# A change to a kernel

A Trainium2 kernel in Tile. Each change is traced through the code before it is run; then its result is given, and at the end why.

## The inputs

The reference program's inputs, by name, type and shape:

~~~text
x: float32 [4, 512, 512]
ctx_512: float32 [4, 512, 128]
g_xattn: float32 [2]
g_ffn: float32 [2]
L0_xattn_Wq: float32 [128, 128]
L0_xattn_Wk: float32 [128, 128]
L0_xattn_gamma_raw: float32 []
L0_ffn_w_gate: float32 [2048, 512]
L0_ffn_w_up: float32 [2048, 512]
L0_ffn_w_down: float32 [512, 2048]
L1_xattn_Wq: float32 [2048, 512]
L1_xattn_w_kc_q: float32 [16, 128, 384]
L1_xattn_w_kc_kv: float32 [16, 128, 128]
L1_xattn_W_qr: float32 [16, 384, 64]
L1_xattn_W_kr: float32 [16, 128, 64]
L1_xattn_Wo: float32 [512, 2048]
L1_ffn_w_norm: float32 [512]
L1_ffn_w_gv: float32 [4096, 512]
L1_ffn_w_out: float32 [512, 2048]
~~~

## The kernel

This version passes the check below.

~~~python
import math
from contextlib import ExitStack
import concourse.bass as bass
import concourse.tile as tile
from concourse import mybir
from concourse.masks import make_identity
from concourse._compat import with_exitstack
F32 = mybir.dt.float32
BF = mybir.dt.bfloat16
AF = mybir.ActivationFunctionType
ALU = mybir.AluOpType
AX = mybir.AxisListType
P = 128
B, S, D = 4, 512, 512
NT = S // P
NC = D // P
FF = 2048
NF = FF // P
DC = 128
NH = 16
DQ = 384
TOPK = max(1, int(S * 0.3))
SIM_SCALE = 1.0 / (math.sqrt(32.0) * 4.0)
EPS = 1e-5
MAGIC = 12582912.0
GONE = -3.0e38
F8 = mybir.dt.float8e4
@with_exitstack
def flamingo_kernel(
    ctx: ExitStack,
    tc: tile.TileContext,
    x, cx, cxT, g_x, g_f, gamma_raw,
    wq0T, wk0T, gateT, upT, downT,
    wqh, wkcq, wkckv, wqr, wkr, woT,
    w_norm, gvT, outT,
    had, cosq, sinq, cosk, sink,
    out,
):
    nc = tc.nc
    const = ctx.enter_context(tc.tile_pool(name="const", bufs=1))
    small = ctx.enter_context(tc.tile_pool(name="small", bufs=4))
    xp = ctx.enter_context(tc.tile_pool(name="xp", bufs=8))
    dram = ctx.enter_context(tc.tile_pool(name="dram", bufs=1, space=bass.MemoryType.DRAM))
    bp = ctx.enter_context(tc.tile_pool(name="bg", bufs=1))
    hp = ctx.enter_context(tc.tile_pool(name="heads", bufs=2))
    wp = ctx.enter_context(tc.tile_pool(name="attn", bufs=2))
    ps = ctx.enter_context(tc.tile_pool(name="ps", bufs=4, space=bass.MemoryType.PSUM))
    pst = ctx.enter_context(tc.tile_pool(name="pst", bufs=2, space=bass.MemoryType.PSUM))
    psb = ctx.enter_context(tc.tile_pool(name="psb", bufs=2, space=bass.MemoryType.PSUM))
    def mm_ps(name):
        return ps.tile([P, 512], F32, tag="mm", name=name)
    def tr_ps(name):
        return pst.tile([P, 4, P], F32, tag="tr", name=name)
    alone = [True]
    turn_of = {"tr": 0, "big": 0, "front": 0}
    def mine(kind, every):
        turn_of[kind] += 1
        return not alone[0] or turn_of[kind] % every == 0
    def bg_ps(name):
        return psb.tile([P, 512], F32, tag="bg", name=name)
    def gate_ps(name):
        return mm_ps(name) if alone[0] else bg_ps(name)
    def bg_tr(name, dt=F32):
        if mine("tr", 4):
            return psb.tile([P, 4, P], dt, tag="bg", name=name)
        return pst.tile([P, 4, P], dt, tag="tr", name=name)
    def two_k(tag, bufs, name):
        return bp.tile([P, 512], F32, tag=tag, name=name, bufs=bufs)
    def front_t(name):
        if mine("front", 2):
            return two_k("front", 3, name)
        return wp.tile([P, 512], F32, tag="pp", name=name, bufs=7)
    def gate_t(name):
        if alone[0]:
            return wp.tile([P, 512], F32, tag="ro", name=name, bufs=7)
        return two_k("gate", 2, name)
    def back_t(name):
        return two_k("back", 2, name)
    def big(name):
        turn_of["big"] += 1
        if not alone[0] or turn_of["big"] % 5 in (1, 3, 0):
            return bp.tile([P, FF], F32, tag="big", name=name, bufs=3)
        t = wp.tile([P, NT, S], F32, tag="pT", name=name)
        return t.rearrange("p j s -> p (j s)")
    ident = const.tile([P, P], F32, tag="ident", name="ident")
    make_identity(nc, ident)
    identb = const.tile([P, P], BF, tag="identb", name="identb")
    nc.vector.tensor_copy(identb, ident)
    ones = const.tile([P, P], F32, tag="ones", name="ones")
    nc.vector.memset(ones, 1.0)
    magic = const.tile([P, 2], F32, tag="magic", name="magic")
    nc.vector.memset(magic[:, 0:1], MAGIC)
    nc.vector.memset(magic[:, 1:2], -MAGIC)
    had_sb = const.tile([P, P], F32, tag="had", name="had_sb")
    nc.scalar.dma_start(had_sb, had)
    wqk = const.tile([P, 2, DC], F32, tag="wqk", name="wqk")
    nc.scalar.dma_start(wqk[:, 0, :], wq0T)
    nc.scalar.dma_start(wqk[:, 1, :], wk0T)
    cos_q = const.tile([P, 3, S], F32, tag="cosq", name="cos_q")
    sin_q = const.tile([P, 3, S], F32, tag="sinq", name="sin_q")
    gx_raw = const.tile([P, 5], F32, tag="graw", name="gx_raw")
    nc.scalar.dma_start(gx_raw[:, 0:2], g_x.partition_broadcast(P))
    nc.scalar.dma_start(gx_raw[:, 2:4], g_f.partition_broadcast(P))
    nc.scalar.dma_start(gx_raw[:, 4:5], gamma_raw.partition_broadcast(P))
    gt = const.tile([P, 4], F32, tag="gt", name="gt")
    nc.scalar.activation(gt, gx_raw[:, 0:4], AF.Tanh)
    tgx0, tgx1, tgf0, tgf1 = (gt[:, i : i + 1] for i in range(4))
    gam = const.tile([P, 1], F32, tag="gam", name="gam")
    nc.scalar.activation(gam, gx_raw[:, 4:5], AF.Sigmoid)
    c_keep = const.tile([P, 1], F32, tag="ck", name="c_keep")
    nc.vector.tensor_scalar(c_keep, gam, -1.0, 1.0, ALU.mult, ALU.add)
    nc.vector.tensor_tensor(c_keep, c_keep, tgx0, ALU.mult)
    c_new = const.tile([P, 1], F32, tag="cn", name="c_new")
    nc.vector.tensor_scalar(c_new, gam, 0.5, tgx0, ALU.mult, ALU.mult)
    def drain(gen):
        try:
            while True:
                next(gen)
        except StopIteration as e:
            return e.value
    def rsqrt_cols(v, n, name):
        w = small.tile([P, n], F32, tag="rs_w", name=f"w_{name}")
        r = small.tile([P, n], F32, tag="rs_r", name=f"r_{name}")
        t = small.tile([P, n], F32, tag="rs_t", name=f"t_{name}")
        nc.vector.tensor_scalar(w, v, EPS, None, ALU.add)
        nc.scalar.activation(t, w, AF.Sqrt)
        nc.vector.reciprocal(r, t)
        nc.vector.tensor_tensor(t, r, r, ALU.mult)
        nc.vector.tensor_tensor(t, t, w, ALU.mult)
        nc.vector.tensor_scalar(t, t, -0.5, 1.5, ALU.mult, ALU.add)
        nc.vector.tensor_tensor(r, r, t, ALU.mult)
        return r
    def ln_stats(tiles, name):
        k = len(tiles)
        st = small.tile([P, k, 6], F32, tag=f"ln_st{k}", name=f"st_{name}")
        mv = small.tile([P, k, 2], F32, tag=f"ln_mv{k}", name=f"mv_{name}")
        for j, t in enumerate(tiles):
            nc.vector.bn_stats(st[:, j, :], t)
            nc.vector.bn_aggr(mv[:, j, :], st[:, j, :])
        return mv, rsqrt_cols(mv[:, :, 1], k, name)
    def ln_tile(dst, src, j, mv, r):
        nc.vector.tensor_scalar(
            dst, src, mv[:, j, 0:1], r[:, j : j + 1], ALU.subtract, ALU.mult
        )
    def scales(amax, mul, name):
        m = small.tile([P, 1], F32, tag="as_m", name=f"m_{name}")
        nc.vector.tensor_scalar(m, amax, mul, EPS, ALU.mult, ALU.max)
        sc = small.tile([P, 1], F32, tag="as_s", name=f"s_{name}")
        nc.vector.reciprocal(sc, m)
        nc.vector.tensor_scalar(sc, sc, 127.0, mul, ALU.mult, ALU.mult)
        return m, sc
    def turned(src, dst, n, name):
        for k in range(n):
            pt = bg_tr(f"ptq_{name}_{k}", BF)
            for c in range(4):
                nc.tensor.transpose(pt[:, c, :], src[:, (4 * k + c) * P : (4 * k + c + 1) * P], identb)
            nc.scalar.copy(dst[:, 4 * k : 4 * k + 4, :], pt)
    def unmagic(dst, src):
        if alone[0]:
            nc.scalar.activation(dst, src, AF.Identity, bias=magic[:, 1:2])
        else:
            nc.vector.tensor_scalar(dst, src, MAGIC, None, ALU.subtract)
    marks = {}
    def ternary(specs, names, hold):
        found = []
        def piece(src, inner, i, name):
            t = big(f"{name}{i}")
            marks["load"] = nc.sync.dma_start(
                t if inner == 1 else t.rearrange("p (c o) -> p c o", c=inner), src(i)
            )
            return t
        for (src, inner, n, dst, count), name in zip(specs, names):
            acc = small.tile([P, n], F32, tag=f"wacc{n}", name=f"acc_{name}")
            held = []
            for i in range(n):
                t = piece(src, inner, i, f"sa_{name}")
                held.append(t)
                junk = bp.tile([P, FF], BF, tag="q", name=f"ja_{name}{i}") if hold else t
                nc.scalar.activation(junk, t, AF.Abs, accum_out=acc[:, i : i + 1])
                yield 4.0
            tot = small.tile([P, 1], F32, tag="wtot", name=f"tot_{name}")
            nc.vector.tensor_reduce(tot, acc, AX.X, ALU.add)
            pt = bg_ps(f"pt_{name}")
            marks["sum"] = nc.tensor.matmul(pt[:, 0:1], ones, tot, start=True, stop=True)
            sc = const.tile([P, 1], F32, tag=f"ws_{name}", name=f"ws_{name}")
            nc.vector.tensor_scalar(sc, pt[:, 0:1], 1.0 / count, EPS, ALU.mult, ALU.max)
            inv = const.tile([P, 1], F32, tag=f"wi_{name}", name=f"wi_{name}")
            nc.vector.reciprocal(inv, sc)
            found.append(sc)
            for i in range(n):
                t = held[i] if hold else piece(src, inner, i, f"sb_{name}")
                nc.scalar.activation(t, t, AF.Identity, scale=inv, bias=magic[:, 0:1])
                marks["sign"] = nc.scalar.activation(
                    dst(i), t, AF.Sign, bias=magic[:, 1:2], saturate=False
                )
                yield 4.0
        return found
    def feed_weights(first, name):
        wa = bp.tile([P, NC, 2 * FF], F8, tag="wa", name=f"wa_{name}")
        wd = bp.tile([P, NF, D], F8, tag="wd", name=f"wd_{name}")
        down = (downT if first else outT).rearrange("(t c p) o -> t p c o", p=P, c=4)
        last = (
            lambda i: down[i], 4, NF // 4,
            lambda i: wd[:, 4 * i : 4 * i + 4, :].rearrange("p c o -> p (c o)"), FF * D,
        )
        if first:
            rows = lambda w: (lambda i: w[i * P : (i + 1) * P, :])
            specs = [
                (rows(gateT), 1, NC, lambda i: wa[:, i, FF:], FF * D),
                (rows(upT), 1, NC, lambda i: wa[:, i, :FF], FF * D),
                last,
            ]
            sg, su, sd = yield from ternary(specs, [f"{name}g", f"{name}u", f"{name}d"], True)
        else:
            part = lambda i: slice((i % 2) * FF, (i % 2 + 1) * FF)
            specs = [
                (
                    lambda i: gvT[(i // 2) * P : (i // 2 + 1) * P, part(i)], 1, 2 * NC,
                    lambda i: wa[:, i // 2, part(i)], 2 * FF * D,
                ),
                last,
            ]
            sg, sd = yield from ternary(specs, [f"{name}v", f"{name}d"], False)
            su = sg
        gd = const.tile([P, 1], F32, tag=f"gd_{name}", name=f"gd_{name}")
        nc.vector.tensor_tensor(gd, sd, tgf0 if first else tgf1, ALU.mult)
        return wa, wd, sg, su, gd
    def woven(*gens):
        live = list(gens)
        while live:
            for gen in list(live):
                try:
                    yield next(gen)
                except StopIteration:
                    live.remove(gen)
    def gated(u, zq, wa, dg, y):
        for o in range(4):
            pg = gate_ps(f"pg_{u}_{o}")
            pu = gate_ps(f"pu_{u}_{o}")
            for pw, at in ((pg, FF + o * 512), (pu, o * 512)):
                for c in range(NC):
                    nc.tensor.matmul(
                        pw, zq[:, c, :], wa[:, c, at : at + 512],
                        start=(c == 0), stop=(c == NC - 1),
                    )
            sg = gate_t(f"sg_{u}_{o}")
            nc.scalar.activation(sg, pg, AF.Silu, scale=dg)
            nc.vector.tensor_tensor(y[:, o * 512 : (o + 1) * 512], sg, pu, ALU.mult)
            yield 0.9
    reached = []
    def tiles(name, ready, wa, back, spread):
        def gate(j):
            zq, dg, du = ready[j]
            y = big(f"ya_{name}_{j}")
            return gated(f"{name}_{j}", zq, wa, dg, y), back(j, y, du)
        def go(gen, parts):
            for _ in range(parts):
                next(gen, None)
        if not alone[0]:
            last = iter(())
            for j in range(NT):
                if j == 2:
                    reached.append(name)
                front, behind = gate(j)
                yield from woven(front, last)
                last = behind
            yield from last
            return
        front, cur = gate(0)
        drain(front)
        last = None
        for j in range(NT):
            front, after = gate(j + 1) if j + 1 < NT else (iter(()), None)
            for k in range(8 if spread else 4):
                if spread:
                    go(cur, 1)
                if k % 2 == 0 or not spread:
                    go(front, 1)
                yield 0.0
            if spread:
                if last:
                    go(last, 4)
                go(cur, 4)
            else:
                go(cur, 4)
            if last:
                drain(last)
            last, cur = cur, after
        drain(last)
        yield 0.0
    def projected(u, z, mul, wd, gd, last):
        parts = 4 if alone[0] and last else 1
        amax = small.tile([P, 1], F32, tag="amax", name=f"amaxh_{u}")
        width = FF // parts
        part = lambda t, k: t[:, k * width : (k + 1) * width]
        if parts > 1:
            am = small.tile([P, parts], F32, tag="amp", name=f"amp_{u}", bufs=1)
            for k in range(parts):
                nc.vector.tensor_reduce(
                    am[:, k : k + 1], part(z, k), AX.X, ALU.max, apply_absolute_value=True
                )
            nc.vector.tensor_reduce(amax, am, AX.X, ALU.max)
        else:
            nc.vector.tensor_reduce(amax, z, AX.X, ALU.max, apply_absolute_value=True)
        yield 2.3
        m, sc = scales(amax, mul, f"h{u}")
        q = bp.tile([P, FF], BF, tag="q", name=f"q_{u}")
        if parts == 1:
            nc.vector.tensor_scalar(z, z, sc, MAGIC, ALU.mult, ALU.add)
            yield 1.9
            unmagic(q, z)
            yield 1.3
        else:
            for k in range(parts):
                nc.vector.tensor_scalar(part(z, k), part(z, k), sc, MAGIC, ALU.mult, ALU.add)
                unmagic(part(q, k), part(z, k))
            yield 1.6
            yield 1.6
        zT = bp.tile([P, NF, P], BF, tag="zT", name=f"zT_{u}")
        turned(q, zT, 4, f"h{u}")
        col = small.tile([P, 1], F32, tag="cols", name=f"col_{u}")
        nc.vector.tensor_scalar(col, m, 1.0 / 127.0, gd, ALU.mult, ALU.mult)
        yield 0.4
        pd = bg_ps(f"pd_{u}")
        for c in range(NF):
            nc.tensor.matmul(
                pd, zT[:, c, :], wd[:, c, :], start=(c == 0), stop=(c == NF - 1)
            )
        return pd, col
    xs = {}
    FILL = 800
    def adjacency(b):
        cT = front_t(f"cT_{b}")
        nc.sync.dma_start(cT, cxT[:, b * S : (b + 1) * S])
        proj = []
        for i in range(2):
            pq = bg_ps(f"pq_{b}_{i}")
            nc.tensor.matmul(pq, wqk[:, i, :], cT, start=True, stop=True)
            t = bp.tile([P, S], F32, tag=f"qk{i}", name=f"qk{i}_{b}")
            nc.scalar.copy(t, pq)
            proj.append(t)
        qT, kT = proj
        if alone[0]:
            adj = hp.tile([P, NT, S], F32, tag="hT", name=f"adj_{b}", bufs=1)
        else:
            adj = big(f"adj_{b}").rearrange("p (j s) -> p j s", j=NT)
        rounds = (TOPK + 7) // 8
        at = (TOPK - 1) % 8
        for two in range(0, NT, 2):
            if two == (0 if alone[0] else NT - 2):
                for k in range(NT):
                    t = xp.tile([P, D], F32, tag="x", name=f"x{b}_{k}")
                    nc.sync.dma_start(t, x[(b * NT + k) * P : (b * NT + k + 1) * P, :])
                    xs[b, k] = t
            pair = range(two, two + 2)
            sims, works, m8 = {}, {}, {}
            for j in pair:
                i = f"{b}_{j}"
                psim = bg_ps(f"psim_{i}")
                nc.tensor.matmul(psim, qT[:, j * P : (j + 1) * P], kT, start=True, stop=True)
                sims[j] = gate_t(f"sim_{i}")
                nc.scalar.activation(sims[j], psim, AF.Copy, scale=SIM_SCALE)
                works[j] = back_t(f"work_{i}")
            cur = dict(sims)
            for r in range(rounds):
                with tc.high_priority(offset=-FILL):
                    for j in pair:
                        m8[j] = small.tile([P, 8], F32, tag="m8", name=f"m8_{b}_{j}_{r}")
                        nc.vector.max(m8[j], cur[j])
                yield 1.3
                with tc.high_priority(offset=-FILL):
                    if r < rounds - 1:
                        for j in pair:
                            nc.vector.match_replace(works[j], m8[j], cur[j], GONE)
                            cur[j] = works[j]
                yield 1.4
            for j in pair:
                sg = front_t(f"sig_{b}_{j}")
                nc.scalar.activation(sg, sims[j], AF.Sigmoid)
                nc.vector.scalar_tensor_tensor(
                    adj[:, j, :], sims[j], m8[j][:, at : at + 1], sg, ALU.is_ge, ALU.mult
                )
        mv, r = ln_stats([xs[b, j] for j in range(NT)], f"a{b}")
        kr = small.tile([P, NT], F32, tag="ckr", name=f"ckr_{b}")
        nc.vector.tensor_scalar(kr, r, c_keep, None, ALU.mult)
        km = small.tile([P, NT], F32, tag="ckm", name=f"ckm_{b}")
        nc.vector.scalar_tensor_tensor(km, mv[:, :, 0], -1.0, kr, ALU.mult, ALU.mult)
        nc.vector.tensor_scalar(kr, kr, 1.0, None, ALU.add)
        yield 5.0
        for j in range(NT):
            i = f"{b}_{j}"
            pt = gate_ps(f"padj_{i}").rearrange("p (k q) -> p k q", k=NT)
            for k in range(NT):
                nc.tensor.transpose(pt[:, k, :], adj[:, k, j * P : (j + 1) * P], ident)
            if alone[0]:
                nc.scalar.activation(
                    xs[b, j], xs[b, j], AF.Identity, bias=km[:, j : j + 1], scale=kr[:, j : j + 1]
                )
            else:
                nc.vector.tensor_scalar(
                    xs[b, j], xs[b, j], kr[:, j : j + 1], km[:, j : j + 1], ALU.mult, ALU.add
                )
            sym = front_t(f"sym_{i}")
            nc.vector.tensor_tensor(sym, adj[:, j, :], pt.rearrange("p k q -> p (k q)"), ALU.add)
            nc.vector.scalar_tensor_tensor(
                xs[b, j], sym, c_new, xs[b, j], ALU.mult, ALU.add
            )
            yield 2.0
    def butterfly(src, dst, pat, parts):
        s4 = src.rearrange(pat, t=2, **parts)
        d4 = dst.rearrange(pat, t=2, **parts)
        return (
            (d4[:, :, 0, :], s4[:, :, 0, :], s4[:, :, 1, :], ALU.add),
            (d4[:, :, 1, :], s4[:, :, 0, :], s4[:, :, 1, :], ALU.subtract),
        )
    def feed0(b, w):
        wa, wd, s_gate, s_up, gd = w
        quick = alone[0]
        if not quick:
            mv, r = ln_stats([xs[b, j] for j in range(NT)], f"f{b}")
            yield 4.5
        ready = []
        for j in range(NT):
            u = f"f{b}_{j}"
            n = front_t(f"n_{u}")
            h = front_t(f"h_{u}")
            if quick:
                mv, r = ln_stats([xs[b, j]], f"f{b}_{j}")
                ln_tile(n, xs[b, j], 0, mv, r)
            else:
                ln_tile(n, xs[b, j], j, mv, r)
            for src, dst, g in ((n, h, 2), (h, n, 1)):
                for args in butterfly(src, dst, "p (g t q) -> p g t q", {"g": g}):
                    (nc.vector if quick else nc.gpsimd).tensor_tensor(*args)
            pt = bg_tr(f"pn_{u}")
            for c in range(NC):
                nc.tensor.transpose(pt[:, c, :], n[:, c * P : (c + 1) * P], ident)
            hT_ = front_t(f"hT_{u}")
            nc.scalar.copy(hT_, pt.rearrange("p c q -> p (c q)"))
            pz = bg_ps(f"pza_{u}")
            for c in range(NC):
                cols = slice(c * P, (c + 1) * P)
                nc.tensor.matmul(pz[:, cols], hT_[:, cols], had_sb, start=True, stop=True)
            amax = small.tile([P, 1], F32, tag="amax", name=f"amaxa_{u}")
            nc.vector.tensor_reduce(amax, pz, AX.X, ALU.max, apply_absolute_value=True)
            yield 1.2
            m, sc = scales(amax, 1.0 / math.sqrt(D), f"a{u}")
            dg = small.tile([P, 1], F32, tag="dg", name=f"dg_{u}", bufs=6)
            nc.vector.tensor_scalar(dg, m, 1.0 / 127.0, s_gate, ALU.mult, ALU.mult)
            du = small.tile([P, 1], F32, tag="du", name=f"du_{u}", bufs=6)
            nc.vector.tensor_scalar(du, m, 1.0 / 127.0, s_up, ALU.mult, ALU.mult)
            nc.vector.tensor_scalar(h, pz, sc, MAGIC, ALU.mult, ALU.add)
            q = bp.tile([P, D], BF, tag="qa", name=f"qa_{u}")
            unmagic(q, h)
            zq = bp.tile([P, NC, P], BF, tag="zq", name=f"zq_{u}", bufs=4)
            turned(q, zq, 1, f"a{u}")
            ready.append((zq, dg, du))
            yield 2.0
        def back(j, ya, du):
            u = f"f{b}_{j}"
            yb = big(f"yb_{u}")
            for src, dst, g in ((ya, yb, 8), (yb, ya, 4), (ya, yb, 2), (yb, ya, 1)):
                for args in butterfly(src, dst, "p (g t q) -> p g t q", {"g": g}):
                    nc.vector.tensor_tensor(*args)
                    yield 1.3
            for k in range(4):
                pt = bg_tr(f"ph_{u}_{k}")
                for c in range(4):
                    at = (4 * k + c) * P
                    nc.tensor.transpose(pt[:, c, :], ya[:, at : at + P], ident)
                hT_ = back_t(f"yT_{u}_{k}")
                nc.scalar.copy(hT_, pt.rearrange("p c q -> p (c q)"))
                pz = bg_ps(f"pzh_{u}_{k}")
                for c in range(4):
                    cols = slice(c * P, (c + 1) * P)
                    nc.tensor.matmul(pz[:, cols], hT_[:, cols], had_sb, start=True, stop=True)
                nc.scalar.activation(
                    yb[:, k * 512 : (k + 1) * 512], pz, AF.Copy, scale=1.0 / math.sqrt(FF)
                )
                yield 0.3
            pd, col = yield from projected(u, yb, du, wd, gd, j == NT - 1)
            nc.vector.scalar_tensor_tensor(xs[b, j], pd, col, xs[b, j], ALU.mult, ALU.add)
            yield 0.8
        yield from tiles(f"f{b}", ready, wa, back, True)
    def feed1(b, w, wn):
        wa, wd, s_gv, _, gd = w
        xr = []
        for j in range(NT):
            if (b, j) in spilled:
                t = xp.tile([P, D], F32, tag="x", name=f"xr{b}_{j}")
                nc.sync.dma_start(t, spilled[b, j])
            else:
                t = xs[b, j]
            xr.append(t)
        mv, r = ln_stats(xr, f"g{b}")
        v = small.tile([P, NT], F32, tag="rms_v", name=f"rv_{b}")
        nc.vector.tensor_tensor(v, r, r, ALU.mult)
        nc.vector.tensor_tensor(v, v, mv[:, :, 1], ALU.mult)
        rr = rsqrt_cols(v, NT, f"rms{b}")
        quick = alone[0]
        if quick:
            cols = small.tile([P, 4, NT], F32, tag="g_cols", name=f"gc_{b}", bufs=1)
            ca, cc, ka, kc = (cols[:, k, :] for k in range(4))
            nc.vector.tensor_tensor(ca, r, rr, ALU.mult)
            nc.vector.scalar_tensor_tensor(cc, mv[:, :, 0], -1.0, ca, ALU.mult, ALU.mult)
        yield 5.5
        ready = []
        for j in range(NT):
            u = f"g{b}_{j}"
            n = front_t(f"n_{u}")
            if quick:
                nc.scalar.activation(
                    n, xr[j], AF.Identity, bias=cc[:, j : j + 1], scale=ca[:, j : j + 1]
                )
                nc.vector.tensor_tensor(n, n, wn, ALU.mult)
            else:
                ln_tile(n, xr[j], j, mv, r)
                nc.vector.scalar_tensor_tensor(xr[j], n, tgf1, xr[j], ALU.mult, ALU.add)
                nc.vector.scalar_tensor_tensor(n, n, rr[:, j : j + 1], wn, ALU.mult, ALU.mult)
            amax = small.tile([P, 1], F32, tag="amax", name=f"amaxg_{u}")
            nc.vector.tensor_reduce(amax, n, AX.X, ALU.max, apply_absolute_value=True)
            yield 2.7
            m, sc = scales(amax, 1.0, f"g{u}")
            du = small.tile([P, 1], F32, tag="du", name=f"du_{u}", bufs=6)
            nc.vector.tensor_scalar(du, m, 1.0 / 127.0, s_gv, ALU.mult, ALU.mult)
            nc.vector.tensor_scalar(n, n, sc, MAGIC, ALU.mult, ALU.add)
            q = bp.tile([P, D], BF, tag="qa", name=f"qa_{u}")
            unmagic(q, n)
            zq = bp.tile([P, NC, P], BF, tag="zq", name=f"zq_{u}", bufs=4)
            turned(q, zq, 1, f"g{u}")
            ready.append((zq, du, du))
            yield 1.8
        if quick:
            nc.vector.tensor_scalar(ka, r, tgf1, None, ALU.mult)
            nc.vector.tensor_tensor(kc, ka, mv[:, :, 0], ALU.mult)
            nc.vector.tensor_scalar(ka, ka, 1.0, None, ALU.add)
        def back(j, y, du):
            u = f"g{b}_{j}"
            if quick:
                nc.vector.tensor_scalar(
                    xr[j], xr[j], ka[:, j : j + 1], kc[:, j : j + 1], ALU.mult, ALU.subtract
                )
            pd, col = yield from projected(u, y, du, wd, gd, j == NT - 1)
            res = back_t(f"res_{u}")
            nc.vector.scalar_tensor_tensor(res, pd, col, xr[j], ALU.mult, ALU.add)
            i = b * NT + j
            nc.sync.dma_start(out[i * P : (i + 1) * P, :], res)
            yield 0.8
        yield from tiles(f"g{b}", ready, wa, back, False)
    NG = NH // 2
    kv, hT = {}, {}
    om_d, kr_d = {}, {}
    spilled = {}
    def ahead():
        cos_k = wp.tile([P, NT, DC], F32, tag="rs", name="cos_k", bufs=3)
        nc.gpsimd.dma_start(cos_k, cosk)
        sin_k = wp.tile([P, NT, DC], F32, tag="rs", name="sin_k", bufs=3)
        nc.gpsimd.dma_start(sin_k, sink)
        kvT = []
        hf = DC // 2
        for b in range(B):
            cb = wp.tile([P, NT, DC], F32, tag="qh", name=f"cb_{b}")
            nc.gpsimd.dma_start(cb, cx[b * S : (b + 1) * S, :].rearrange("(j p) d -> p j d", p=P))
            t = const.tile([P, NT, DC], F32, tag=f"kv{b}", name=f"kv_{b}")
            nc.gpsimd.tensor_tensor(t, cb, cos_k, ALU.mult)
            rt = wp.tile([P, NT, DC], F32, tag="rs", name=f"rt_{b}", bufs=3)
            nc.gpsimd.tensor_tensor(rt[:, :, :hf], cb[:, :, hf:], sin_k[:, :, :hf], ALU.mult)
            nc.gpsimd.tensor_tensor(rt[:, :, hf:], cb[:, :, :hf], sin_k[:, :, hf:], ALU.mult)
            nc.gpsimd.tensor_tensor(t, t, rt, ALU.add)
            kv[b] = t
        yield
        for h in range(NH):
            wv = hp.tile([P, DC], F32, tag="wk", name=f"wv_{h}", bufs=3)
            nc.sync.dma_start(wv, wkckv[h])
            wo = wp.tile([P, D], F32, tag="rs", name=f"wo_{h}", bufs=3)
            nc.sync.dma_start(wo, woT[h])
            po = mm_ps(f"pO_{h}")
            nc.tensor.matmul(po, wv, wo, start=True, stop=True)
            om = wp.tile([P, D], F32, tag="cxo", name=f"oms_{h}", bufs=3)
            nc.scalar.copy(om, po)
            d = dram.tile([P, D], F32, tag=f"om{h}", name=f"omd_{h}")
            nc.gpsimd.dma_start(d, om)
            om_d[h] = d
            yield
        for b in range(B):
            pt = tr_ps(f"pkv_{b}")
            for j in range(NT):
                nc.tensor.transpose(pt[:, j, :], kv[b][:, j, :], ident)
            tT = two_k("gate", 2, f"kvT_{b}") if b < 2 else hp.tile([P, S], F32, tag="om", name=f"kvT_{b}")
            nc.scalar.copy(tT, pt.rearrange("p j q -> p (j q)"))
            kvT.append(tT)
            yield
        for g in range(NG):
            wk = hp.tile([P, P], F32, tag="wk", name=f"wk_{g}", bufs=3)
            nc.sync.dma_start(wk, wkr[g])
            for b in range(B):
                pk = mm_ps(f"pk_{b}_{g}")
                nc.tensor.matmul(pk, wk, kvT[b], start=True, stop=True)
                k = wp.tile([P, S], F32, tag="cxo", name=f"krs_{b}_{g}", bufs=3)
                nc.scalar.copy(k, pk)
                d = dram.tile([P, S], F32, tag=f"kr{b}_{g}", name=f"krd_{b}_{g}")
                nc.gpsimd.dma_start(d, k)
                kr_d[b, g] = d
                yield
    def hidden_T(b):
        mv, r = ln_stats([xs[b, j] for j in range(NT)], f"q{b}")
        t = hp.tile([P, NC, S], F32, tag="hT", name=f"hT_{b}", bufs=1)
        for j in range(NT):
            n = wp.tile([P, D], F32, tag="pp", name=f"nq_{b}_{j}", bufs=7)
            ln_tile(n, xs[b, j], j, mv, r)
            pt = tr_ps(f"phT_{b}_{j}")
            for c in range(NC):
                nc.tensor.transpose(pt[:, c, :], n[:, c * P : (c + 1) * P], ident)
            nc.scalar.copy(t[:, :, j * P : (j + 1) * P], pt)
        hT[b] = t
    def query_weights(b, g):
        u = f"{b}_{g}"
        wqs = []
        for i in range(2):
            wq = hp.tile([P, NC, P], F32, tag="wq", name=f"wq_{u}_{i}")
            nc.sync.dma_start(wq, wqh[2 * g + i])
            wqs.append(wq)
        wc = hp.tile([P, 6 * P], F32, tag="wc", name=f"wc_{u}", bufs=1)
        nc.sync.dma_start(wc, wkcq[g])
        wr = hp.tile([P, 3 * P], F32, tag="wr", name=f"wr_{u}", bufs=1)
        nc.sync.dma_start(wr, wqr[g])
        return wqs, wc, wr
    def out_weights(b, g):
        oms = []
        for h in (2 * g, 2 * g + 1):
            om = hp.tile([P, D], F32, tag="om", name=f"om_{b}_{h}")
            nc.sync.dma_start(om, om_d[h])
            oms.append(om)
        return oms
    def halves(o, lhs, rhs, **flags):
        nc.tensor.matmul(o[64:, :], lhs[1], rhs[1], skip_group_check=True, **flags)
        with tc.high_priority():
            nc.tensor.matmul(o[:64, :], lhs[0], rhs[0], skip_group_check=True, **flags)
    class Pair:
        def __init__(self, b, g):
            self.b, self.g, self.u = b, g, f"{b}_{g}"
            self.qhs, self.ros, self.pps = [], {}, {}
        def head(self, i):
            pq = mm_ps(f"pqh_{self.u}_{i}")
            for c in range(NC):
                nc.tensor.matmul(
                    pq, self.wqs[i][:, c, :], hT[self.b][:, c, :],
                    start=(c == 0), stop=(c == NC - 1),
                )
            qh = wp.tile([P, S], F32, tag="qh", name=f"qh_{self.u}_{i}")
            nc.scalar.copy(qh, pq)
            self.qhs.append(qh)
        def rope(self, i):
            both = []
            for o in range(2):
                pb = mm_ps(f"pb_{self.u}_{i}_{o}")
                at = (2 * i + o) * P
                nc.tensor.matmul(
                    pb, self.wc[:, at : at + P], self.qhs[i if i < 2 else o], start=True, stop=True
                )
                both.append(pb)
            for o in range(2):
                t = o if i < 2 else 2
                ro = wp.tile([P, S], F32, tag="ro", name=f"ro_{self.u}_{i}_{o}", bufs=7)
                rs = wp.tile([P, S], F32, tag="rs", name=f"rs_{self.u}_{i}_{o}", bufs=3)
                nc.vector.tensor_tensor(ro, both[o], cos_q[:, t, :], ALU.mult)
                if i < 2:
                    nc.vector.tensor_tensor(rs, both[1 - o], sin_q[:, t, :], ALU.mult)
                else:
                    for to, fro in ((slice(0, 64), slice(64, P)), (slice(64, P), slice(0, 64))):
                        nc.vector.tensor_tensor(rs[to, :], both[o][fro, :], sin_q[to, t, :], ALU.mult)
                nc.gpsimd.tensor_tensor(ro, ro, rs, ALU.add)
                self.ros[i, o] = ro
        def rotated(self):
            wr, ros, u = self.wr, self.ros, self.u
            self.kr = wp.tile([P, S], F32, tag="kr", name=f"kr_{u}", bufs=1)
            nc.sync.dma_start(self.kr, kr_d[self.b, self.g])
            pr = mm_ps(f"pr_{u}")
            for o in range(3):
                at = 2 * o * 64
                halves(
                    pr, (wr[:, at : at + 64], wr[:, at + 64 : at + P]),
                    (ros[0, o], ros[1, o]) if o < 2 else (ros[2, 0], ros[2, 1]),
                    start=(o == 0), stop=(o == 2),
                )
            self.qr = wp.tile([P, S], F32, tag="qr", name=f"qr_{u}", bufs=1)
            nc.scalar.copy(self.qr, pr)
            self.pT = [
                wp.tile([P, NT, S], F32, tag="pT", name=f"pT_{u}_{i}") for i in range(2)
            ]
        def scores(self, j):
            pss = []
            for i in range(2):
                half = slice(64 * i, 64 * i + 64)
                p = mm_ps(f"pss_{self.u}_{i}_{j}")
                args = (p, self.qr[half, j * P : (j + 1) * P], self.kr[half, :])
                if i == 0:
                    nc.tensor.matmul(*args, start=True, stop=True)
                else:
                    with tc.high_priority():
                        nc.tensor.matmul(*args, start=True, stop=True)
                pss.append(p)
            for i in range(2):
                v = f"{self.u}_{i}_{j}"
                nm = small.tile([P, 1], F32, tag="nm", name=f"nm_{v}")
                nc.vector.tensor_reduce(nm, pss[i], AX.X, ALU.max, negate=True)
                pp = wp.tile([P, S], F32, tag="pp", name=f"pp_{v}", bufs=7)
                sm = small.tile([P, 1], F32, tag="sm", name=f"sm_{v}")
                nc.scalar.activation(pp, pss[i], AF.Exp, bias=nm, accum_out=sm)
                rs = small.tile([P, 1], F32, tag="rsm", name=f"rsm_{v}")
                nc.vector.reciprocal(rs, sm)
                nc.scalar.activation(pp, pp, AF.Copy, scale=rs)
                self.pps[i, j] = pp
        def turn(self, j):
            for i in range(2):
                pt = tr_ps(f"ppt_{self.u}_{i}_{j}")
                pp = self.pps.pop((i, j))
                for l in range(NT):
                    nc.tensor.transpose(pt[:, l, :], pp[:, l * P : (l + 1) * P], ident)
                nc.scalar.copy(self.pT[i][:, :, j * P : (j + 1) * P], pt)
        def attended(self):
            self.cxo = []
            for i in range(2):
                pc = mm_ps(f"pc_{self.u}_{i}")
                for l in range(NT):
                    nc.tensor.matmul(
                        pc, kv[self.b][:, l, :], self.pT[i][:, l, :],
                        start=(l == 0), stop=(l == NT - 1),
                    )
                cxo = wp.tile([P, S], F32, tag="cxo", name=f"cxo_{self.u}_{i}", bufs=3)
                nc.scalar.copy(cxo, pc)
                self.cxo.append(cxo)
        def added(self):
            for j in range(NT):
                po = mm_ps(f"po_{self.u}_{j}")
                for i in range(2):
                    nc.tensor.matmul(
                        po, self.cxo[i][:, j * P : (j + 1) * P], self.oms[i],
                        start=(i == 0), stop=(i == 1),
                    )
                t = xs[self.b, j]
                nc.vector.scalar_tensor_tensor(t, po, tgx1, t, ALU.mult, ALU.add)
    def begin(b, g):
        p = Pair(b, g)
        p.wqs, p.wc, p.wr = query_weights(b, g)
        return p
    def attention(first):
        order = [(b, g) for b in range(B) for g in range(NG)]
        cur = first
        for at, (b, g) in enumerate(order):
            nxt = begin(*order[at + 1]) if at + 1 < len(order) else None
            cur.oms = out_weights(b, g)
            fresh = nxt is not None and nxt.b != b
            for j in range(NT):
                cur.scores(j)
                if nxt:
                    if j == 0:
                        if fresh:
                            hidden_T(nxt.b)
                        nxt.head(0)
                    elif j == 1:
                        nxt.rope(0)
                        nxt.head(1)
                    elif j == 2:
                        nxt.rope(1)
                    else:
                        nxt.rope(2)
                if j > 1:
                    cur.turn(j - 2)
                yield b, g
            cur.turn(NT - 2)
            cur.turn(NT - 1)
            if nxt:
                nxt.rotated()
            cur.attended()
            cur.added()
            if g == NG - 1 and b < B - 1:
                for j in range(NT):
                    d = dram.tile([P, D], F32, tag=f"xd{b}_{j}", name=f"xd_{b}_{j}")
                    nc.sync.dma_start(d, xs[b, j])
                    spilled[b, j] = d
            cur = nxt
    def step(gen, parts):
        for _ in range(parts):
            next(gen, None)
    a0, early, fw = adjacency(0), ahead(), feed_weights(True, "w0")
    step(early, 1)
    w0 = None
    for k in range(NT * ((TOPK + 7) // 8)):
        step(a0, 1)
        if k >= 8 and k % 2 == 0 and w0 is None:
            try:
                next(fw)
            except StopIteration as e:
                w0 = e.value
    w0 = w0 or drain(fw)
    behind = ExitStack()
    for ins in marks.values():
        behind.enter_context(tc.issue_after(ins.ins))
    with behind:
        step(early, 20)
    nc.scalar.dma_start(cos_q, cosq)
    nc.scalar.dma_start(sin_q, sinq)
    with tc.issue_after(marks["load"].ins):
        first = begin(0, 0)
    f0 = feed0(0, w0)
    step(a0, 1)
    for _ in range(NT):
        step(a0, 1)
        step(f0, 2)
    drain(a0)
    for _ in f0:
        step(early, 1)
    drain(early)
    hidden_T(0)
    first.head(0)
    first.head(1)
    for i in range(3):
        first.rope(i)
    first.rotated()
    alone[0] = False
    w1 = []
    def before(b):
        yield from adjacency(b)
        yield from feed0(b, w0)
    def last_weights():
        w1.append((yield from feed_weights(False, "w1")))
        wn = bp.tile([P, D], F32, tag="qk0", name="wn")
        nc.sync.dma_start(wn, w_norm.partition_broadcast(P))
        w1.append(wn)
        for b in range(B - 1):
            yield from feed1(b, *w1)
    total = B * NG * NT
    per = NG * NT
    jobs = [(before(b), 230.0, b * per - NT) for b in range(1, B)]
    jobs.append((last_weights(), 260.0, total))
    job = 0
    done, spent = 0, 0.0
    for _ in attention(first):
        done += 1
        while job < len(jobs):
            gen, cost, until = jobs[job]
            start = jobs[job - 1][2] if job else 0
            want = cost * (done - start) / (until - start)
            ended = False
            while spent < want or done >= until:
                if f"g{B - 2}" in reached:
                    break
                try:
                    spent += next(gen)
                except StopIteration:
                    ended = True
                    break
            if not ended:
                break
            if done < until:
                jobs[job] = (iter(()), 0.0, until)
                break
            job, spent = job + 1, 0.0
    rest = jobs[-1][0]
    while f"g{B - 2}" not in reached:
        next(rest)
    alone[0] = True
    for _ in feed1(B - 1, *w1):
        alone[0] = False
        step(rest, 2)
        alone[0] = True
    drain(rest)
def _hadamard(n):
    import numpy as np
    h = np.ones((1, 1), np.float32)
    while h.shape[0] < n:
        h = np.block([[h, h], [h, -h]])
    return np.ascontiguousarray(h, dtype=np.float32)
def _rope(length, dim):
    import numpy as np
    inv = np.float32(1.0) / np.power(
        np.float32(10000.0), np.arange(0, dim, 2, dtype=np.float32) / np.float32(dim)
    )
    f = np.arange(length, dtype=np.float32)[:, None] * inv.astype(np.float32)[None, :]
    return (
        np.repeat(np.sin(f), 2, axis=-1).astype(np.float32),
        np.repeat(np.cos(f), 2, axis=-1).astype(np.float32),
    )
def _constants():
    import numpy as np
    sin, cos = _rope(S, DQ)
    half = DQ // 2
    sign = np.where(np.arange(DQ) < half, -1.0, 1.0).astype(np.float32)
    sin = sin * sign
    order = np.concatenate(_query_chunks())
    q = lambda t: np.ascontiguousarray(t.T[order].reshape(3, P, S).transpose(1, 0, 2))
    cosq, sinq = q(cos), q(sin)
    sin, cos = _rope(S, DC)
    sin = sin * np.where(np.arange(DC) < DC // 2, -1.0, 1.0).astype(np.float32)
    k = lambda t: np.ascontiguousarray(t.reshape(NT, P, DC).transpose(1, 0, 2))
    return {"had": _hadamard(P), "cosq": cosq, "sinq": sinq, "cosk": k(cos), "sink": k(sin)}
def _query_chunks():
    import numpy as np
    half = DQ // 2
    a, c = np.arange(P), np.arange(P, half)
    return a, a + half, c, c + half
def _pair_columns(w):
    import numpy as np
    a, a1, c, c1 = _query_chunks()
    e, o = w[0::2], w[1::2]
    return np.concatenate(
        [w_[:, :, r] for w_, r in ((e, a), (e, a1), (o, a), (o, a1), (e, c), (e, c1), (o, c), (o, c1))],
        axis=2,
    )
def _pair_rows(w):
    import numpy as np
    a, a1, c, c1 = _query_chunks()
    last = np.concatenate([c, c1])
    return np.concatenate([w_[:, r] for r in (a, a1, last) for w_ in (w[0::2], w[1::2])], axis=2)
_OUT = ((B, S, D), "float32")
def kernel(**inputs):
    import numpy as np
    import concourse.bacc as bacc
    from concourse.bass_utils import run_bass_kernel_spmd as run
    a = {k: np.asarray(v) for k, v in inputs.items()}
    feeds = {
        "x": a["x"].reshape(B * S, D),
        "cx": a["ctx_512"].reshape(B * S, DC),
        "cxT": a["ctx_512"].reshape(B * S, DC).T,
        "g_x": a["g_xattn"],
        "g_f": a["g_ffn"],
        "gamma_raw": a["L0_xattn_gamma_raw"].reshape(1),
        "wq0T": a["L0_xattn_Wq"].T,
        "wk0T": a["L0_xattn_Wk"].T,
        "gateT": a["L0_ffn_w_gate"].T,
        "upT": a["L0_ffn_w_up"].T,
        "downT": a["L0_ffn_w_down"].T,
        "wqh": a["L1_xattn_Wq"].reshape(NH, P, NC, P).transpose(0, 3, 2, 1),
        "wkcq": _pair_columns(a["L1_xattn_w_kc_q"]),
        "wkckv": a["L1_xattn_w_kc_kv"],
        "wqr": _pair_rows(a["L1_xattn_W_qr"]),
        "wkr": a["L1_xattn_W_kr"].reshape(NH // 2, 2, DC, 64).transpose(0, 2, 1, 3).reshape(NH // 2, DC, P),
        "woT": a["L1_xattn_Wo"].T.reshape(NH, P, D),
        "w_norm": a["L1_ffn_w_norm"],
        "gvT": a["L1_ffn_w_gv"].T,
        "outT": a["L1_ffn_w_out"].T,
        **_constants(),
    }
    nc = bacc.Bacc("TRN2", target_bir_lowering=False, num_devices=1)
    arrays, args = {}, {}
    for name, v in feeds.items():
        v = np.ascontiguousarray(v)
        arrays[f"in_{name}"] = v
        args[name] = nc.dram_tensor(
            f"in_{name}", v.shape, mybir.dt.from_np(v.dtype), kind="ExternalInput"
        ).ap()
    args["out"] = nc.dram_tensor(
        "out_0", (B * S, D), F32, kind="ExternalOutput"
    ).ap()
    with tile.TileContext(nc) as tc:
        flamingo_kernel(tc, **args)
    r = run(nc, [arrays], core_ids=[0])
    return r.results[0]["out_0"].reshape(B, S, D)
~~~

## The check

Each version is built for the chip and then run in the instruction-level simulator with its race detector on. The run must end, and the outputs must be finite and agree with the reference within bounds. A version can fail by a data race, a semaphore race, a deadlock, NaN or inf, wrong values, a read of memory that it has not written, or a refusal by the build. The simulator fills memory that was never written with NaN and refuses most reads of bytes that still belong to an earlier tile. Tile gives a tile its slot at its first write; tiles of one tag take their slots in the order in which the code first writes them, while other ready work may be reordered; a deadlock over slots is found when the kernel is built. The race detector takes semaphore waits and drains, with what follows from them, as order. Queue order serves between TensorE's matmuls and transposes, except in the row-tile case below; on another engine it does not order a compute instruction's write after an earlier compute instruction's read, whatever the distance. It also counts as data races, when nothing orders them, two engines on one PSUM bank and 32-partition quadrant, reads included; two matmuls from different row tiles of one tiling mode into one bank and quadrant; and two Pool instructions in which different Q7 cores both read or both write the same 16 partitions, the cores being counted from each operand's start partition. A wait on an engine's compute instruction covers its earlier compute instructions. Most reads of SBUF or PSUM bytes last written under another tensor's name are refused, padding included.

## Change 1, to the kernel above

~~~diff
--- before.py
+++ after.py
@@ -556,7 +556,6 @@
         nc.gpsimd.dma_start(cos_k, cosk)
         sin_k = wp.tile([P, NT, DC], F32, tag="rs", name="sin_k", bufs=3)
         nc.gpsimd.dma_start(sin_k, sink)
-        kvT = []
         hf = DC // 2
         for b in range(B):
             cb = wp.tile([P, NT, DC], F32, tag="qh", name=f"cb_{b}")
@@ -582,26 +581,28 @@
             nc.gpsimd.dma_start(d, om)
             om_d[h] = d
             yield
-        for b in range(B):
-            pt = tr_ps(f"pkv_{b}")
-            for j in range(NT):
-                nc.tensor.transpose(pt[:, j, :], kv[b][:, j, :], ident)
-            tT = two_k("gate", 2, f"kvT_{b}") if b < 2 else hp.tile([P, S], F32, tag="om", name=f"kvT_{b}")
-            nc.scalar.copy(tT, pt.rearrange("p j q -> p (j q)"))
-            kvT.append(tT)
+        yield from keys(0)
+    def keys(b):
+        pt = bg_tr(f"pkv_{b}")
+        for j in range(NT):
+            nc.tensor.transpose(pt[:, j, :], kv[b][:, j, :], ident)
+        kvT = bp.tile([P, FF], BF, tag="q", name=f"kvT_{b}").bitcast(F32)[:, 0:S]
+        nc.scalar.copy(kvT, pt.rearrange("p j q -> p (j q)"))
+        yield
+        for g in range(NG):
+            wk = hp.tile([P, P], F32, tag="wk", name=f"wk_{b}_{g}", bufs=3)
+            nc.sync.dma_start(wk, wkr[g])
+            pk = gate_ps(f"pk_{b}_{g}")
+            nc.tensor.matmul(pk, wk, kvT, start=True, stop=True)
+            if alone[0]:
+                k = wp.tile([P, S], F32, tag="cxo", name=f"krs_{b}_{g}", bufs=3)
+            else:
+                k = front_t(f"krs_{b}_{g}")
+            nc.scalar.copy(k, pk)
+            d = dram.tile([P, S], F32, tag=f"kr{b}_{g}", name=f"krd_{b}_{g}")
+            nc.gpsimd.dma_start(d, k)
+            kr_d[b, g] = d
             yield
-        for g in range(NG):
-            wk = hp.tile([P, P], F32, tag="wk", name=f"wk_{g}", bufs=3)
-            nc.sync.dma_start(wk, wkr[g])
-            for b in range(B):
-                pk = mm_ps(f"pk_{b}_{g}")
-                nc.tensor.matmul(pk, wk, kvT[b], start=True, stop=True)
-                k = wp.tile([P, S], F32, tag="cxo", name=f"krs_{b}_{g}", bufs=3)
-                nc.scalar.copy(k, pk)
-                d = dram.tile([P, S], F32, tag=f"kr{b}_{g}", name=f"krd_{b}_{g}")
-                nc.gpsimd.dma_start(d, k)
-                kr_d[b, g] = d
-                yield
     def hidden_T(b):
         mv, r = ln_stats([xs[b, j] for j in range(NT)], f"q{b}")
         t = hp.tile([P, NC, S], F32, tag="hT", name=f"hT_{b}", bufs=1)
@@ -798,7 +799,7 @@
     for ins in marks.values():
         behind.enter_context(tc.issue_after(ins.ins))
     with behind:
-        step(early, 20)
+        step(early, 25)
     nc.scalar.dma_start(cos_q, cosq)
     nc.scalar.dma_start(sin_q, sinq)
     with tc.issue_after(marks["load"].ins):
@@ -821,7 +822,12 @@
     alone[0] = False
     w1 = []
     def before(b):
-        yield from adjacency(b)
+        k = keys(b)
+        for n, cost in enumerate(adjacency(b)):
+            yield cost
+            if n % 6 == 6 - 1:
+                step(k, 1)
+        drain(k)
         yield from feed0(b, w0)
     def last_weights():
         w1.append((yield from feed_weights(False, "w1")))
~~~

### Trace

1. The hunks in order.
 - Hunk 1 drops the list `kvT` in `ahead`.
 - Hunk 2 replaces the four-batch `kvT` and `kr` loops with `yield from keys(0)` and a new generator `keys(b)`. It moves `pkv` from `tr_ps` to `bg_tr`, `kvT` from tags "gate"/"om" to tag "q" (bf16 [P, 2048] viewed as fp32, columns 0:512), `pk` to `gate_ps`, and `krs` to "cxo" or "front".
 - Hunk 3 changes `step(early, 20)` to 25.
 - Hunk 4 steps `keys(b)` from inside `before(b)`, every sixth yield of `adjacency(b)`, then drains it.

2. Is `keys` bound when `ahead` calls it? `ahead()` only creates a generator. The name is looked up on a later `next`, after `def keys` has run in the enclosing function. `NG`, `kv` and `kr_d` are set earlier. Closed.

3. How far does `step(early, 25)` go? One step is already spent on the first `yield`. The head loop yields 16 times, `keys(0)` once after the copy and then 8 times: 16 + 1 + 8 = 25. The last step stops at the yield after g = 7, with every `kr_d[0, g]` written. The former total was 16 + 4 + 32, so 20 used to end after the transposes. `first.rotated()` reads `kr_d[0, 0]` after `drain(early)`, so the key exists.

4. The view. `[P, FF]` in BF is 4096 bytes a partition; as F32 it is 1024 elements, and `[:, 0:S]` takes the first 512, 2048 bytes. The ACT copy writes [P, 512] from a source of 4·128 = 512 columns. The matmul reads the same 512 as its moving operand, with 128 contraction rows and N = 512, one bank. The other 2048 bytes are neither written nor read by this tile. Start alignment is that of a tile slot. Whether the tile object offers `bitcast` is not shown by another printed use; the call is ordinary in form, and only a small build risk remains.

5. Tag "q" has `bufs=1`. Can `kvT` meet another live `q`? In the first phase, `junk` tiles of `ternary` use it, with `w0` complete in code before the 25 steps. `keys(0)` writes it once, and its eight matmuls are all emitted before `f0` takes its first step. `f0` takes "q" in `projected`, behind those readers. No holder waits on a later taker of the tag.

6. Tag "q" during attention. `before(1)` runs `adjacency(1)`, which makes no "q" tile, with `keys(1)` inside; `drain(k)` comes before `feed0(1, w0)`. `before(2)` starts only after `before(1)` ends, since `job + 1` follows `ended`. `last_weights` comes after `before(3)`. So `kvT_b` is never open in code while `projected` takes a `q`. Closed by `drain(k)`.

7. The step counts of `keys` in `before`. `rounds` = (153 + 7)//8 = 20; each round yields twice, so each pair of rows yields 40 and two pairs 80. Adding 1 and 4 gives 85. Steps of `k` fall at n = 5, 11, 17, …, 83: 14 of them. The ninth, at n = 53, reaches g = 7; the tenth, at n = 59, ends it. Later `step` calls use `next(gen, None)`, harmless on a finished generator.

8. Is `kr_d[b, g]` made before it is read? The first read for b = 1 is `nxt.rotated()` at the end of pair (0, 7). Job 1 has `until` = 32 − 4 = 28. At done = 28, yielded in pair (0, 6), the condition `done >= until` runs the generator to its end; `reached` cannot yet hold "g2". All eight DRAM tiles are therefore traced a full pair earlier. For b = 2 and 3 the limits are 60 and 92, with the same margin. Tile derives the semaphore from the `krd` write on gpsimd to the sync load, which the Trainium skill requires for a DMA that reads what another wrote.

9. The "front" tag, three slots, with `alone[0]` false. Code order for one batch: `cT`, k0 to k4 (n = 11 to 35), `sig` of j = 0 and 1 (on the resume before n = 40), k5 to k7, `sig` 2 and 3, four `sym`. `cT` is freed by the two projection matmuls at the start. Each k is freed by its gpsimd store. A `sig` waits on `m8` of the last round, which runs at lower priority, but `max` and `match_replace` need only "m8" and "back" tiles, never a "front" slot. k6 can wait for `sig0`; `sig0` does not wait for k6. No cycle.

10. The "bg" banks, two slots. Could a pair of open tiles block the transposes? `pkv` is written and copied before a yield. `pk` is written and copied before a yield. `psim` for both rows of a pair is copied by ACT before the first round yields. `psim` of j = 2, 3 precedes `pk` 5 in code, so it does not wait on it. The copy of `pk` 6 may wait for the "front" slot of `sig0`, which comes free after DVE work that uses no PSUM. The chain ends.

11. Does `mine("tr", 4)` in the first phase shift things? `pkv_0` is call 1, so it takes "tr"; `f0` now starts at call 2. Which of `pn`, `ptq` and `ph` fall to "bg" moves by one. Each is drained by an ACT copy in the same stretch of code, and `pd` is taken after all transposes and consumed with no yield between. The shift carries no held slot.

12. `issue_after`. `keys(0)` is traced in the block, so its PE, ACT and sync instructions follow `marks["sum"]`, `marks["sign"]` and `marks["load"]`. Those belong to `w0`, traced earlier, and need only "big", "q", "bg" and constants. None needs `keys(0)`. The "q" used by `junk` precedes `kvT` in code too. No reverse edge.

13. "wk" with three slots: `wk_{b}_{g}` is freed by one matmul; names are distinct from `wv_{h}`. `kv[b]` is a const tile written by gpsimd in the first step of `ahead` and kept, and `attended` still reads it. Under the bank rules, PE writes `pk` and ACT reads it with Tile's dependence between; two live tiles do not share a bank. The gpsimd DMA touches SBUF and DRAM only.

14. Space. No tag widens: "q" is still 4096 bytes, "front" 3 × 2048, and "gate" and "om" keep their other users. No sum is needed.

15. Values. `krs_{b}_{g}` is still `wkr[g]` transposed against `kvT` of batch b, in fp32; only loop order and buffers change.

16. Weighing. The riskiest access is `kvT` in the single "q" slot across ten resumptions, closed by `drain(k)` ahead of `feed0`. Next are the "front" tiles behind low-priority work, closed by step 9. The one unseen point is the view call of step 4. The forecast is a pass.

Verdict before the run: it passes the check (chance of passing: 85 in 100).

### Result

The version passed the check.

## Why change 1 passed

A near version deadlocked:

~~~text
DeadlockException: Deadlock detected!
Tile x2_0_5501 (needed by I-5502, InstDMACopy from kernel.py::353) is waiting for a slot of tag 'x' of pool 'xp' (bufs=8); all of that tag's slots are held by x0_0_163, x0_1_165, x0_2_167, x0_3_169, x1_0_2430, x1_1_2432, x1_2_2434, x1_3_2436.
Tile wk_1_3_2293 (needed by I-2294, InstDMACopy from kernel.py::594) is waiting for a slot of tag 'wk' of pool 'heads' (bufs=3); all of that tag's slots are held by wk_1_0_2015, wk_1_1_2087, wk_1_2_2161.
Tile kvT_1_1954 (needed by I-1955, InstTensorCopy from kernel.py::590) is waiting for a slot of tag 'gate' of pool 'bg' (bufs=2); all of that tag's slots are held by sim_1_0_1923, sim_1_1_1928.
[cut]
~~~

From that version to this one:

~~~diff
--- before.py
+++ after.py
@@ -587,5 +587,5 @@
         for j in range(NT):
             nc.tensor.transpose(pt[:, j, :], kv[b][:, j, :], ident)
-        kvT = two_k("gate", 2, f"kvT_{b}")
+        kvT = bp.tile([P, FF], BF, tag="q", name=f"kvT_{b}").bitcast(F32)[:, 0:S]
         nc.scalar.copy(kvT, pt.rearrange("p j q -> p (j q)"))
         yield
~~~

The easiest break is the slot that `kvT` takes while `adjacency` is half done. With `alone[0]` false, `gate_t` gives `sims` the two "gate" slots, and they stay held until the closing `nc.vector.scalar_tensor_tensor(` has read them. That instruction needs `sg = front_t(f"sig_{b}_{j}")`. In code order five `krs` tiles (n = 11 to 35) are written in the three-slot "front" tag before `sig` 0. Tiles of one tag are first written in code order, so `sig` waits for `krs`, `krs` for `pk`, and `pk` for `kvT`.

The near version took `kvT` from `two_k("gate", 2, f"kvT_{b}")`. Its message shows `kvT_1_1954` waiting for "gate", held by `sim_1_0_1923` and `sim_1_1_1928`. `wk_1_3_2293` waits behind three `wk` tiles whose matmuls read `kvT`. The "front" link is likely, since the message is cut. The rule, from the check and the message, is that a slot is granted at first write and a cycle over slots is refused at build.

Here `kvT` takes tag "q", which `adjacency` never uses. Its previous holder is a `q` of an earlier `projected`, which waits on nothing in `keys(b)`, and `drain(k)` puts the batch's own `q` tiles after `kvT`.

On a chip. No chip run of this version is shown, and a pass in the simulator leaves that open.

The trace in hindsight. Steps 5 and 6 decided it: "q" has no holder that waits on `kvT`. Step 9 says "`sig0` does not wait for k6", which is true, but it leaves out that `sig0` does wait for k0 to k4 by tag order, the link that closes the near version's cycle. False words:
- Step 9, "A `sig` waits on `m8`": the Sigmoid reads only `sims[j]`; the later `scalar_tensor_tensor` reads `m8`.
- Step 9, "need only "m8" and "back" tiles": the first round's `max` and `match_replace` also read `sims`, which hold the "gate" slots.
- Step 12, "need only "big", "q", "bg" and constants": `marks["sum"]` also reads `tot` from `small`, and the last `marks["sign"]` writes `wd`.

The result settles step 4's doubt over `bitcast`. Step 9's reading of `high_priority(offset=-FILL)` as lower priority rests on code not printed.

To carry over. When a tile's making is interleaved with a generator that holds all slots of a tag, check whether the holders' release waits, through first-write order in any other tag, on that new tile; if so, it must not share the held tag.
